# A change to a kernel

A Trainium2 kernel in raw Bass. Each change is traced through the code before it is run; then its result is given, and at the end why.

## The kernel

This version passes the check below. Parts that the changes do not touch are left out, as marked.

~~~python
import math
from contextlib import ExitStack
import concourse.bass as bass
from concourse import mybir
P = 128
ALU = mybir.AluOpType
ACT = mybir.ActivationFunctionType
AX_X = mybir.AxisListType.X
F32 = mybir.dt.float32
F32R = mybir.dt.float32r
BF16 = mybir.dt.bfloat16
FP8 = mybir.dt.float8e4
I32 = mybir.dt.int32
U16 = mybir.dt.uint16
EXP_CAP = 30.0
DEN_FLOOR = 1e-8
MASKED = -1e30
EXPONENT = 0x7F800000
BLOCK = 32
CAPPED_EXP = math.exp(EXP_CAP)
SMALLEST, LARGEST = 2.0 ** -120, 2.0 ** 120
E2M3_MAX, E2M1_MAX = 7.5, 6.0
ROUND_1_BIT = 1.5 * 2.0 ** 22
class Chain:
    def __init__(self, eng, sem, per_turn, turn):
        self.eng, self.sem, self.per_turn, self.turn, self.n = eng, sem, per_turn, turn, 0
    def link(self, ins):
        self.n += 1
        ins.then_inc(self.sem, 1)
        self.eng.wait_ge(self.sem, self.turn * self.per_turn + self.n)
def adaln_attention_ffn(nc, x, fside, cond, w1, u1, w2, u2, w_qkv, w_o, w_gate, w_up, w_down, out):
    B, _, CJ, T = x.shape
    C = CJ * P
    HD = 32
    GROUPS = C // P
    HG = P // HD
    TT = T // P
    F = w_gate.shape[2]
    FJ = F // P
    FC = FJ // 4
    WC = F // 512
    CAUSAL = [T - P * k for k in range(TT)]
    P_AT = [sum(CAUSAL[:k]) for k in range(TT)]
    P_LEN = sum(CAUSAL)
    UNITS = HG * TT
    SCALE = HD ** -0.5
    nc.disable_value_cache = True
    with ExitStack() as ctx:
        def sb(name, shape, dt):
            return ctx.enter_context(nc.sbuf_tensor(name, shape, dt))
        def sem(name):
            return ctx.enter_context(nc.semaphore(name))
        wqkv = sb("wqkv", [P, CJ, 3 * C], F32)
        wo = sb("wo", [P, GROUPS, C], F32)
        gate_q = sb("gate_q", [P, CJ, F], BF16)
        up_q = sb("up_q", [P, CJ, F], BF16)
        down_q = sb("down_q", [P, FJ, C], BF16)
        ident = sb("ident", [P, P], F32)
        identb = sb("identb", [P, P], BF16)
        hide_kq = sb("hide_kq", [P, P], BF16)
        hide_qk = sb("hide_qk", [P, P], BF16)
        ones = sb("ones", [P, HD], F32)
        pick = sb("pick", [P, HG, P], BF16)
        pickf = sb("pickf", [P, HG], F32)
        tf = sb("tf", [P, B], F32)
        tf2 = sb("tf2", [P, B], F32)
# ... lines 67 to 91 left out
        negmax = sb("negmax", [P, 2, TT, HG], F32)
        maxrow = sb("maxrow", [P, 2, T], BF16)
        HT = HG * T
        region_at = (nc.sbuf_base + 31) // 32 * 32
        region = sb("region", [P, 4 * HT + HG * P_LEN], F32)
        def cut(at, n, dt, pattern=None, **sizes):
            v = region[:, at:at + n]
            v = v if dt == F32 else v.bitcast(dt)
            return v.rearrange(pattern, **sizes) if pattern else v
        stacks = nc.alloc_sbuf_tensor_at("stacks", [P, 4, HG, T], F32R, offset=region_at)
        at_stack = [2, 0]
        qs, ks = [stacks[:, a] for a in at_stack], [stacks[:, a + 1] for a in at_stack]
        probs = cut(4 * HT, HG * P_LEN, F32, "p (i t) -> p i t", i=HG)
# ... lines 105 to 121 left out
        bank = [ctx.enter_context(nc.psum_tensor(f"bank{i}", [P, 512], F32)) for i in range(8)]
# ... lines 123 to 154 left out
        qk_low = sem("qk_low")
        stacked = [[sem(f"stacked{s}_{i}") for i in range(HG)] for s in range(2)]
        s_ready = sem("s_ready")
        max_taken = sem("max_taken")
        mt_ready = sem("mt_ready")
        mt_high = sem("mt_high")
        mt_low = sem("mt_low")
        st_ready = sem("st_ready")
        p_ready = sem("p_ready")
        pv_ready = sem("pv_ready")
# ... lines 165 to 169 left out
        xq_ready = sem("xq_ready")
        gu_ready = sem("gu_ready")
        silu_ready = sem("silu_ready")
        inter_ready = sem("inter_ready")
        iq_ready = sem("iq_ready")
        down_ready = sem("down_ready")
        out_ready = sem("out_ready")
        stored = sem("stored")
        WU = 4 * B
        block = ctx.enter_context(nc.Block())
        def landing(n):
            return inter[:, 4 * (n % 4):4 * (n % 4) + 4, :]
        def qk_banks(g):
            return (bank[6:8], bank[4:6], bank[0:2], bank[0:2])[g]
        def unit(b, u):
            return u // CJ % 2 == 0, u % CJ, CJ + b * (2 * CJ) + u
        def fside_tile(b, u):
            return fside[b if type(u) is int and u < CJ else b + 1, :, u % CJ, :]
        @block.sync
        def _(sp):
            sp.sem_inc(out_ready, 1)
            sp.sem_inc(down_ready, 1)
            for t, d in ((condb, cond), (wu[:, 0, :], w1), (wu[:, 1, :], w2), (wu[:, 2, :], u1), (wu[:, 3, :], u2)):
                sp.dma_start(t, d).then_inc(small_in, 16)
            for j in range(2):
                sp.dma_start(kt[:, j, :], fside[0, :, j, :]).then_inc(k_in[j], 16)
            sp.dma_start(h[:, :, :], x[0]).then_inc(h_in, 16)
            sources = [(w, c) for w in (w_gate, w_up) for c in range(WC)]
            for n, (w, c) in enumerate(sources):
                if n >= 4:
                    sp.wait_ge(quartered, n - 3)
                sp.dma_start(landing(n), w[:, :, 512 * c:512 * c + 512]).then_inc(chunk_in[n % 4], 16)
                if n == 3:
                    sp.dma_start(wqkv[:, :, :], w_qkv).then_inc(weights_in, 16)
                    sp.dma_start(wo[:, :, :], w_o).then_inc(weights_in, 16)
                    sp.dma_start(xt[:, :, :], x[0]).then_inc(x_in, 16)
            for c in range(FC):
                n = 2 * WC + c
                sp.wait_ge(quartered, n - 3)
                sp.dma_start(landing(n), w_down[:, 4 * c:4 * c + 4, :]).then_inc(chunk_in[n % 4], 16)
            def stack(b, g):
                s, at = g % 2, at_stack[g % 2]
                sp.wait_ge(qk_low, b * (2 * GROUPS) + 2 * g + 2)
                for i in range(HG):
                    if g >= 2:
                        sp.wait_ge(st_ready, b * (GROUPS * UNITS) + (g - 2) * UNITS + TT * (i + 1))
                    rows = slice(HD * i, HD * i + HD)
                    for r, (q, k) in enumerate(((0, 2), (0, 3), (1, 2), (1, 3))):
                        sp.dma_start(stacks[HD * r:HD * r + HD, at:at + 2, i, :].bitcast(F32),
                                     halves[rows, q:k + 1:k - q, :].bitcast(F32)).then_inc(stacked[s][i], 16)
            def turn(b, more):
                sp.wait_ge(down_ready, 1 + b)
                stack(b, 1)
                for g in range(2, GROUPS):
                    if g == GROUPS - 1 and more:
                        sp.wait_ge(qk_ready, b * (2 * GROUPS) + 2 * GROUPS)
                        sp.dma_start(h[:, :, :], x[b + 1]).then_inc(h_in, 16)
                    stack(b, g)
                if more:
                    sp.wait_ge(iq_ready, b * FC + FC)
                    stack(b + 1, 0)
                for j in range(CJ):
                    sp.wait_ge(out_ready, 1 + b * CJ + j + 1)
                    sp.dma_start(out[b, :, j, :], xt[:, j, :]).then_inc(stored, 16)
                sp.wait_ge(stored, b * (16 * CJ) + 16 * CJ)
                if more:
                    sp.dma_start(xt[:, :, :], x[b + 1]).then_inc(x_in, 16)
            sp.wait_ge(quartered, 2 * WC + 2)
            stack(0, 0)
            sp.wait_ge(quartered, 2 * WC + FC)
            with sp.Fori(0, B - 1) as b:
                turn(b, True)
            turn(B - 1, False)
            sp.wait_ge(weights_in, 32)
        @block.gpsimd
        def _(pool):
            nc.gpsimd.memset(ident[:, :], 0.0).then_inc(made, 1)
            nc.gpsimd.memset(hide_kq[:, :], 0.0).then_inc(made, 1)
            nc.gpsimd.memset(hide_qk[:, :], 0.0).then_inc(made, 1)
            nc.gpsimd.memset(pickf[:, :], 0.0).then_inc(made, 1)
            nc.gpsimd.memset(ones[:, :], 1.0).then_inc(made, 1)
            nc.gpsimd.memset(maxrow[:, :, :], 0.0).then_inc(made, 1)
            pool.wait_ge(made, 6)
            nc.gpsimd.affine_select(out=ident[:, :], in_=ident[:, :], compare_op=ALU.not_equal, fill=1.0,
                                    base=0, pattern=[[-1, P]], channel_multiplier=1).then_inc(made, 1)
            nc.gpsimd.affine_select(out=hide_kq[:, :], in_=hide_kq[:, :], compare_op=ALU.is_ge, fill=MASKED,
                                    base=0, pattern=[[1, P]], channel_multiplier=-1).then_inc(made, 1)
            nc.gpsimd.affine_select(out=hide_qk[:, :], in_=hide_qk[:, :], compare_op=ALU.is_ge, fill=MASKED,
                                    base=0, pattern=[[-1, P]], channel_multiplier=1).then_inc(made, 1)
            nc.gpsimd.affine_select(out=pickf[:, :], in_=pickf[:, :], compare_op=ALU.not_equal, fill=1.0,
                                    base=0, pattern=[[-1, HG]], channel_multiplier=1).then_inc(made, 1)
            pool.wait_ge(made, 10)
            nc.gpsimd.affine_select(out=pickf[:, :], in_=pickf[:, :], compare_op=ALU.not_equal, fill=1.0,
                                    base=-HD, pattern=[[-1, HG]], channel_multiplier=1).then_inc(made, 1)
        @block.scalar
        def _(act):
            def table(n):
                nc.scalar.add_instruction(mybir.InstLoadActFuncSet(name=nc.get_next_instruction_name(), act_func_set_id=n))
            def cap_exp(b, u):
                act.wait_ge(capped, unit(b, u)[2] + 1)
                nc.scalar.activation(ek[:, :], ek[:, :], ACT.Exp).then_inc(ek_ready, 1)
            def weigh(b, u):
                second, j, U = unit(b, u)
                act.wait_ge(k_in[u % 2], (CJ // 2) * 16 + b * (16 * CJ) + 16 * (u // 2) + 16)
                if not (type(U) is int and U == 0):
                    act.wait_ge(summed, U)
                nc.scalar.activation(eu[:, :], kt[:, u % 2, :], ACT.Exp,
                                     bias=wu[:, 2 + second, j:j + 1]).then_inc(eu_ready, 1)
                for f, tile in enumerate((fd, fn)):
                    act.wait_ge(fwd_ready, 2 * U + f + 1)
                    nc.scalar.activation(tile[:, :], tile[:, :], ACT.Copy,
                                         scale=omd2[:, CJ * second + j:CJ * second + j + 1]).then_inc(weighted, 1)
            def reciprocals(b, u, last=2 * CJ):
                U = unit(b, u)[2]
                act.wait_ge(den_ready, U + 1)
                nc.scalar.activation(rec[:, :], den[:, :], ACT.Ln).then_inc(rec_ready, 1)
                act.wait_ge(rec_ready, 2 * U + 1)
                nc.scalar.activation(rec[:, :], rec[:, :], ACT.Exp, scale=-1.0).then_inc(rec_ready, 1)
                if u + 2 < last:
                    act.dma_start(kt[:, u % 2, :], fside_tile(b, u + 2)).then_inc(k_in[u % 2], 16)
            table(6)
            act.wait_ge(small_in, 80)
            nc.scalar.activation(ew[:, :, :], wu[:, 0:2, :], ACT.Exp).then_inc(exp_w, 1)
            act.wait_ge(exp_w, 1)
            nc.scalar.activation(ew[:, :, :], ew[:, :, :], ACT.Exp, scale=-1.0).then_inc(exp_w, 1)
            act.wait_ge(setup, 1)
            nc.scalar.activation(tf[:, :], tf[:, :], ACT.Exp, scale=-1.0).then_inc(exp_w, 1)
            table(0)
            act.wait_ge(h_in, 16)
            nc.scalar.activation(h[:, :, :], h[:, :, :], ACT.Tanh, scale=0.5).then_inc(tanh_ready, 1)
            table(6)
            def halve(n):
                act.wait_ge(chunk_in[n % 4], 16 * (n // 4) + 16)
                high = landing(n).bitcast(U16).rearrange("... (t h) -> ... t h", h=2)[..., 1]
                nc.scalar.activation((q16, q16_2)[n % 2].bitcast(U16), high, ACT.Copy).then_inc(halved, 1)
            cap_exp(-1, CJ)
            halve(0)
# ... lines 307 to 321 left out
            def copy_values(b, first, last):
                for t in range(first, last):
                    act.wait_ge(v_ready, b * TT + t + 1)
                    nc.scalar.activation(v_sb[:, t, :], bank[4 + t % 2][:, :], ACT.Copy).then_inc(v_copied, 1)
            def high_parts(b, g):
                qk_bank = qk_banks(g)
                for s in range(2):
                    act.wait_ge(qk_ready, b * (2 * GROUPS) + 2 * g + s + 1)
                    if s == 0 and not (g == 0 and type(b) is int and b == 0):
                        for head in stacked[(g - 1) % 2]:
                            act.wait_ge(head, b * (STACK_INC * GROUPS // 2) + STACK_INC * ((g + 1) // 2))
                    nc.scalar.activation(halves[:, 2 * s, :], qk_bank[s][:, :], ACT.Copy).then_inc(qk_high, 1)
            def max_high(b, g):
                act.wait_ge(mt_ready, b * GROUPS + g + 1)
                if g >= 2:
                    act.wait_ge(st_ready, b * (GROUPS * UNITS) + (g - 1) * UNITS)
                nc.scalar.activation(maxrow[0:HG, g % 2, :], bank[2][0:HG, :], ACT.Copy).then_inc(mt_high, 1)
            def exps(b, g, first, last):
                for n in range(first, last):
                    i, t = n // TT, n % TT
                    act.wait_ge(st_ready, b * (GROUPS * UNITS) + g * UNITS + n + 1)
                    nc.scalar.activation(probs[:, i, P_AT[t]:P_AT[t] + CAUSAL[t]],
                                         bank[4 + n % 2][:, 0:CAUSAL[t]], ACT.Exp,
                                         scale=SCALE).then_inc(p_ready, 1)
            def sum_reciprocal(b, g):
                act.wait_ge(pv_ready, b * GROUPS + g + 1)
                nc.scalar.activation(rsum[:, :], bank[7][:, :], ACT.Ln).then_inc(rsum_ready, 1)
                act.wait_ge(rsum_ready, b * (2 * GROUPS) + 2 * g + 1)
                nc.scalar.activation(rsum[:, :], rsum[:, :], ACT.Exp, scale=-1.0).then_inc(rsum_ready, 1)
            def turn(b, more):
                last = 2 * CJ + 2 if more else CJ
                scans = 2 * CJ if more else CJ
                weigh(b, 0)
                high_parts(b, 1)
                cap_exp(b, 1)
                reciprocals(b, 0, last)
                weigh(b, 1)
                max_high(b, 0)
                cap_exp(b, 2)
                for g in range(GROUPS):
                    u = 2 * g + 1
                    if g:
                        act.wait_ge(pv_ready, b * GROUPS + g)
                    exps(b, g, 0, 4)
                    if g:
                        sum_reciprocal(b, g - 1)
                    exps(b, g, 4, 6)
                    if g < 2:
                        high_parts(b, g + 2)
                    exps(b, g, 6, 10)
                    if u < scans:
                        reciprocals(b, u, last)
                    exps(b, g, 10, 12)
                    if u + 1 < scans:
                        weigh(b, u + 1)
                    exps(b, g, 12, 14)
                    if u + 2 < scans:
                        cap_exp(b, u + 2)
                    exps(b, g, 14, 16)
                    if g + 1 < GROUPS:
                        max_high(b, g + 1)
                    if u + 1 == CJ and more:
                        table(0)
                        act.wait_ge(h_in, b * 16 + 32)
                        nc.scalar.activation(h[:, :, :], h[:, :, :], ACT.Tanh, scale=0.5).then_inc(tanh_ready, 1)
                        table(6)
                    if u + 1 < scans:
                        reciprocals(b, u + 1, last)
                        weigh(b, u + 2)
                    if u + 3 < scans or (u + 3 == scans + 2 and more):
                        cap_exp(b, u + 3 if u + 3 < scans else scans)
                sum_reciprocal(b, GROUPS - 1)
                if more:
                    copy_values(b + 1, 0, 2)
                table(18)
                for j in range(CJ):
                    act.wait_ge(x2_ready, b * CJ + j + 1)
                    nc.scalar.activation(tanh2[:, j, :], xt[:, j, :], ACT.Tanh, scale=0.5).then_inc(tanh2_ready, 1)
                if more:
                    copy_values(b + 1, 2, TT)
                    high_parts(b + 1, 0)
                for f in range(FJ):
                    act.wait_ge(gu_ready, b * FJ + f + 1)
                    if f >= 2:
                        act.wait_ge(inter_ready, b * FJ + f - 1)
                    nc.scalar.activation(silu[:, f % 2, :], bank[2 * (f % 4)][:, :], ACT.Silu).then_inc(silu_ready, 1)
                if more:
                    table(6)
            copy_values(0, 0, TT)
            high_parts(0, 0)
            with act.Fori(0, B - 1) as b:
                turn(b, True)
            table(6)
            turn(B - 1, False)
        def over(t, n=4):
            return t.rearrange("p (o t) -> p o t", o=1).to_broadcast([P, n, T])
        def carry():
            nc.vector.memset(carrier[:, :], 0.0)
        def exponents(ch, src, dst):
            high = src.bitcast(U16).rearrange("... (t h) -> ... t h", h=2)[..., 1]
            ch.link(nc.vector.tensor_scalar(dst.bitcast(U16), high, 0x7F80, None, ALU.bitwise_and))
        def spread_top(ch, groups):
            step = 1
            while step < groups:
                carry()
                ch.link(nc.vector.stream_shuffle(moved_e.bitcast(F32), top_e.bitcast(F32), [r ^ step for r in range(32)]))
                ch.link(nc.vector.tensor_tensor(top_e, top_e, moved_e, ALU.max))
                step *= 2
        def magnitude(ch, tile, first):
            exponents(ch, tile, top_e if first else tile_e)
            if not first:
                ch.link(nc.vector.tensor_tensor(top_e, top_e, tile_e, ALU.max))
        def act_scales(ch, groups):
            spread_top(ch, groups)
            ch.link(nc.vector.tensor_scalar(top_e, top_e, SMALLEST, LARGEST, ALU.max, ALU.min))
            nc.vector.tensor_scalar(scale_b[:, :], top_e, 16.0, None, ALU.mult)
            ch.link(nc.vector.tensor_scalar(inv.bitcast(U16), top_e.bitcast(U16), -1.0, float(250 << 7), ALU.mult, ALU.add))
        def round_acts(ch, src, dst):
            carry()
            ch.link(nc.vector.tensor_tensor(q8, src, over(inv), ALU.mult, saturate=False))
            carry()
            ch.link(nc.vector.tensor_scalar(q16, q8, E2M3_MAX / 64, -E2M3_MAX / 64, ALU.min, ALU.max))
            return nc.vector.tensor_tensor(dst, q16, over(scale_b), ALU.mult)
        class Lane:
            def __init__(self, dve, sem, q16, pair_e, top_e, moved_e, scale, top, bottom):
                self.dve, self.sem, self.n = dve, sem, 0
                self.q16, self.pair_e, self.top_e, self.moved_e = q16, pair_e, top_e, moved_e
                self.scale, self.top, self.bottom = scale, top, bottom
            def after(self):
                self.dve.wait_ge(self.sem, self.n)
            def step(self, ins):
                self.n += 1
                ins.then_inc(self.sem, 1)
        def top_exponents(lanes, copies):
            for i, l in enumerate(lanes):
                l.dve.wait_ge(halved, copies + i + 1)
                l.step(nc.vector.tensor_scalar(l.q16.bitcast(U16), l.q16.bitcast(U16), 0x7F80, None, ALU.bitwise_and))
            for l in lanes:
                l.after()
                nc.vector.tensor_tensor(l.pair_e, l.q16[:, 0:2, :], l.q16[:, 2:4, :], ALU.max).then_inc(topped, 1)
            for i, l in enumerate(lanes):
                l.dve.wait_ge(topped, copies + i + 1)
                l.step(nc.vector.tensor_tensor(l.top_e, l.pair_e[:, 0, :], l.pair_e[:, 1, :], ALU.max))
# ... lines 465 to 479 left out
        def round_weights(lanes, srcs, dsts, before, of=None):
# ... lines 481 to 497 left out
        def _(dve):
# ... lines 499 to 515 left out
            def batch_constants(part, b, k):
                cols = slice(CJ * part, CJ * part + CJ)
                col = b if type(b) is int else None
                src = decay_all[:, b, cols] if col is not None else decay_all[:, bass.ds(b, 1), cols].rearrange("p o c -> p (o c)")
                g = gain_all[:, b, :] if col is not None else gain_all[:, bass.ds(b, 1), :].rearrange("p o c -> p (o c)")
                nc.vector.tensor_copy(decay[:, cols], src)
                nc.vector.tensor_copy(gain[:, part:part + 1], g).then_inc(consts_set, 1)
                dve.wait_ge(consts_set, k + 1)
                nc.vector.tensor_tensor(omd2[:, cols], decay[:, cols], decay[:, cols], ALU.mult).then_inc(consts_set, 1)
                dve.wait_ge(consts_set, k + 2)
                nc.vector.tensor_scalar(omd2[:, cols], omd2[:, cols], -1.0, 1.0, ALU.mult, ALU.add).then_inc(consts_set, 1)
                dve.wait_ge(consts_set, k + 3)
            def cap(b, u):
                dve.wait_ge(k_in[u % 2], (CJ // 2) * 16 + b * (16 * CJ) + 16 * (u // 2) + 16)
                nc.vector.tensor_scalar(ek[:, :], kt[:, u % 2, :], EXP_CAP, None, ALU.min).then_inc(capped, 1)
            def forward(b, u):
                second, j, U = unit(b, u)
                d = decay[:, CJ * second + j:CJ * second + j + 1]
                dve.wait_ge(ek_ready, U + 1)
                if not (type(U) is int and U == 0):
                    dve.wait_ge(num_ready, U)
                nc.vector.tensor_tensor(ekv[:, :], ek[:, :], kt[:, u % 2, :], ALU.mult).then_inc(ekv_ready, 1)
                nc.vector.tensor_tensor_scan(fd[:, :], d.to_broadcast([P, T]), ek[:, :], 0.0, ALU.mult, ALU.add).then_inc(scanned, 1)
                dve.wait_ge(ekv_ready, U + 1)
                nc.vector.tensor_tensor_scan(fn[:, :], d.to_broadcast([P, T]), ekv[:, :], 0.0, ALU.mult, ALU.add).then_inc(scanned, 1)
                dve.wait_ge(scanned, 2 * U + 1)
                nc.vector.tensor_tensor(ends[:, 0:1], fd[:, T - 1:T], d, ALU.mult).then_inc(fwd_ready, 1)
                dve.wait_ge(scanned, 2 * U + 2)
                nc.vector.tensor_tensor(ends[:, 1:2], fn[:, T - 1:T], d, ALU.mult).then_inc(fwd_ready, 1)
            def backward(b, u):
                second, j, U = unit(b, u)
                d = decay[:, CJ * second + j:CJ * second + j + 1]
                if not (type(U) is int and U == 0):
                    dve.wait_ge(divided, U)
                    if u % (2 * CJ) != CJ:
                        dve.wait_ge(h_ready, b * CJ + CJ + min(u, 2 * CJ) - CJ if u > CJ else b * CJ + CJ)
                for f, (tile, dst) in enumerate(((fd, den), (fn, num))):
                    dve.wait_ge(weighted, 2 * U + f + 1)
                    dve.wait_ge(fwd_ready, 2 * U + f + 1)
                    nc.vector.tensor_tensor_scan(dst[:, ::-1], d.to_broadcast([P, T]), tile[:, ::-1],
                                                 ends[:, f:f + 1], ALU.mult, ALU.add).then_inc(bwd_ready, 1)
            def add_own(b, u):
                U = unit(b, u)[2]
                dve.wait_ge(eu_ready, U + 1)
                nc.vector.scalar_tensor_tensor(ekv[:, :], eu[:, :], CAPPED_EXP, kt[:, u % 2, :], ALU.min, ALU.mult).then_inc(euv_ready, 1)
                dve.wait_ge(bwd_ready, 2 * U + 1)
                nc.vector.scalar_tensor_tensor(den[:, :], eu[:, :], CAPPED_EXP, den[:, :], ALU.min, ALU.add).then_inc(summed, 1)
                dve.wait_ge(euv_ready, U + 1)
                dve.wait_ge(bwd_ready, 2 * U + 2)
                nc.vector.tensor_tensor(num[:, :], num[:, :], ekv[:, :], ALU.add).then_inc(num_ready, 1)
                dve.wait_ge(summed, U + 1)
                nc.vector.tensor_scalar(den[:, :], den[:, :], DEN_FLOOR, None, ALU.max).then_inc(den_ready, 1)
            def finish(b, u):
                second, j, U = unit(b, u)
                dve.wait_ge(rec_ready, 2 * U + 2)
                dve.wait_ge(den_ready, U + 1)
                nc.vector.tensor_tensor(den[:, :], den[:, :], rec[:, :], ALU.mult).then_inc(newton, 1)
                dve.wait_ge(num_ready, U + 1)
                nc.vector.scalar_tensor_tensor(num[:, :], num[:, :], gain[:, second:second + 1], rec[:, :], ALU.mult, ALU.mult).then_inc(newton, 1)
                dve.wait_ge(newton, 2 * U + 2)
                o = ratio2[:, j, :] if second else num[:, :]
                quotient = nc.vector.scalar_tensor_tensor(o, den[:, :], 2.0, num[:, :], ALU.subtract, ALU.mult)
                quotient.then_inc(divided, 1)
                if not second:
                    dve.wait_ge(tanh_ready, 1 + b + 1)
                    dve.wait_ge(divided, U + 1)
                    quotient = nc.vector.scalar_tensor_tensor(h[:, j, :], h[:, j, :], 1.0, num[:, :], ALU.add, ALU.mult)
                    quotient.then_inc(h_ready, 1)
# ... lines 584 to 611 left out
            for l, kept in ((a, inv), (c, c.bottom)):
                l.after()
                l.step(nc.vector.tensor_tensor(l.top_e, l.top_e, kept, ALU.max))
            a.after()
            c.after()
            a.step(nc.vector.tensor_tensor(a.top_e, a.top_e, c.top_e, ALU.max))
            spread_tops([a], BLOCK // FJ)
            round_weights(lanes, [landing(n + 2), landing(n + 3)], [down_q[:, 4 * i:4 * i + 4, :] for i in (2, 3)], n, a)
            for i, l in enumerate(lanes):
                dve.wait_ge(halved, n + 4 + i + 1)
                l.after()
                l.step(nc.vector.tensor_scalar(l.q16.bitcast(U16), l.q16.bitcast(U16), 0x7F80, None, ALU.bitwise_and))
            round_weights(lanes, [landing(n), landing(n + 1)], [down_q[:, 4 * i:4 * i + 4, :] for i in (0, 1)], n + 2, a)
            wq_done.extend(l.n for l in lanes)
            def low_parts(b, g):
                qk_bank = qk_banks(g)
                for s in range(2):
                    dve.wait_ge(qk_high, b * (2 * GROUPS) + 2 * g + s + 1)
                    nc.vector.tensor_tensor(halves[:, 2 * s + 1, :], qk_bank[s][:, :], halves[:, 2 * s, :].bitcast(F32),
                                            ALU.subtract).then_inc(qk_low, 1)
            def maxima(b, g, first, last):
                if g >= 2 and first == 0 and last:
                    dve.wait_ge(mt_ready, b * GROUPS + g - 1)
                for n in range(first, last):
                    i, t = n // TT, n % TT
                    dve.wait_ge(s_ready, b * (GROUPS * UNITS) + g * UNITS + n + 1)
                    nc.vector.tensor_reduce(negmax[:, g % 2, t, i:i + 1], bank[2 + n % 2][:, 0:P * (t + 1)], AX_X,
                                            ALU.max, negate=True).then_inc(max_taken, 1)
            def max_low(b, g):
                dve.wait_ge(mt_high, b * GROUPS + g + 1)
                nc.vector.tensor_tensor(maxrow[HD:HD + HG, g % 2, :], bank[2][0:HG, :], maxrow[0:HG, g % 2, :],
                                        ALU.subtract).then_inc(mt_low, 1)
            def normalise(b, g):
                G = b * GROUPS + g
                dve.wait_ge(rsum_ready, b * (2 * GROUPS) + 2 * g + 2)
                nc.vector.tensor_tensor(attn[:, g, :], bank[7][:, :], rsum[:, :], ALU.mult).then_inc(refined, 1)
                dve.wait_ge(refined, 2 * G + 1)
                nc.vector.scalar_tensor_tensor(rsum[:, :], attn[:, g, :], 2.0, rsum[:, :], ALU.subtract, ALU.mult).then_inc(refined, 1)
                dve.wait_ge(refined, 2 * G + 2)
                nc.vector.scalar_tensor_tensor(attn[:, g, :], bank[6][:, :], -1.0, rsum[:, :], ALU.mult, ALU.mult).then_inc(normed, 1)
            def turn(b, more):
                scans = 2 * CJ if more else CJ
                batch_constants(1, b, b * 6 + 3)
                maxima(b, 0, 0, 3)
                forward(b, 0)
                maxima(b, 0, 3, 6)
                low_parts(b, 1)
                cap(b, 1)
                maxima(b, 0, 6, 8)
                backward(b, 0)
                maxima(b, 0, 8, 11)
                add_own(b, 0)
                maxima(b, 0, 11, 14)
                forward(b, 1)
                maxima(b, 0, 14, 16)
                finish(b, 0)
                max_low(b, 0)
                cap(b, 2)
                for g in range(GROUPS):
                    u = 2 * g + 1
                    nxt = UNITS if g + 1 < GROUPS else 0
                    maxima(b, g + 1, 0, min(nxt, 3))
                    if u < scans:
                        backward(b, u)
                    maxima(b, g + 1, 3, min(nxt, 5))
                    if u < scans:
                        add_own(b, u)
                    maxima(b, g + 1, 5, min(nxt, 7))
                    if g < 2:
                        low_parts(b, g + 2)
                    maxima(b, g + 1, 7, min(nxt, 9))
                    if g:
                        normalise(b, g - 1)
                    if u + 1 == CJ and more:
                        batch_constants(0, b + 1, b * 6 + 6)
                    maxima(b, g + 1, 9, min(nxt, 11))
                    if u + 1 < scans:
                        forward(b, u + 1)
                    maxima(b, g + 1, 11, min(nxt, 13))
                    if u < scans:
                        finish(b, u)
                    if u + 2 < scans:
                        cap(b, u + 2)
                    maxima(b, g + 1, 13, min(nxt, 16))
                    if u + 1 < scans:
                        backward(b, u + 1)
                    if g + 1 < GROUPS:
                        max_low(b, g + 1)
                    if u + 1 < scans:
                        add_own(b, u + 1)
                        forward(b, u + 2)
                        finish(b, u + 1)
                    if u + 3 < scans or (u + 3 == scans + 2 and more):
                        cap(b, u + 3 if u + 3 < scans else scans)
                normalise(b, GROUPS - 1)
                qc = Chain(dve, quant, QUANT_STEPS, b)
                def join(j):
                    dve.wait_ge(tanh2_ready, b * CJ + j + 1)
                    dve.wait_ge(divided, CJ + b * (2 * CJ) + CJ)
                    qc.link(nc.vector.scalar_tensor_tensor(ratio2[:, j, :], tanh2[:, j, :], 1.0, ratio2[:, j, :], ALU.add, ALU.mult))
                    magnitude(qc, ratio2[:, j, :], j == 0)
                dve.wait_ge(x_in, b * 16 + 16)
                for j in range(CJ):
                    dve.wait_ge(proj_ready, b * CJ + j + 1)
                    nc.vector.tensor_tensor(xt[:, j, :], bank[j][:, :], xt[:, j, :], ALU.add).then_inc(x2_ready, 1)
                    if j:
                        join(j - 1)
# ... lines 719 to 723 left out
                for f in range(FJ):
                    dve.wait_ge(silu_ready, b * FJ + f + 1)
                    nc.vector.tensor_tensor(inter[:, f, :], bank[2 * (f % 4) + 1][:, :], silu[:, f % 2, :],
                                            ALU.mult).then_inc(inter_ready, 1)
                    dve.wait_ge(inter_ready, b * FJ + f + 1)
                    magnitude(qc, inter[:, f, :], f == 0)
                act_scales(qc, BLOCK // FJ)
                for c in range(FC):
                    round_acts(qc, inter[:, 4 * c:4 * c + 4, :], inter_q[:, 4 * c:4 * c + 4, :]).then_inc(iq_ready, 1)
                assert qc.n == QUANT_STEPS, qc.n
                for j in range(CJ):
                    dve.wait_ge(down_ready, b + 2)
                    nc.vector.tensor_tensor(xt[:, j, :], bank[j][:, :], xt[:, j, :], ALU.add).then_inc(out_ready, 1)
            low_parts(0, 0)
            with dve.Fori(0, B - 1) as b:
                turn(b, True)
            turn(B - 1, False)
        @block.tensor
        def _(pe):
            def project_values(b, first, last):
                pe.wait_ge(h_ready, b * CJ + CJ)
                for t in range(first, last):
                    if t >= 2:
                        pe.wait_ge(v_copied, b * TT + t - 1)
                    for j in range(CJ):
                        mm = nc.tensor.matmul(bank[4 + t % 2][:, :], h[:, j, P * t:P * t + P], wqkv[:, j, 2 * C:3 * C],
                                              start=(j == 0), stop=(j == CJ - 1))
                    mm.then_inc(v_ready, 1)
            def project_qk(b, g, s, first=0, last=CJ):
                if s == 0 and g == 3:
                    pe.wait_ge(qk_low, b * (2 * GROUPS) + 2 * g)
                for j in range(first, last):
                    mm = nc.tensor.matmul(qk_banks(g)[s][:, :], wqkv[:, j, C * s + P * g:C * s + P * g + P], h[:, j, :],
                                          start=(j == 0), stop=(j == CJ - 1))
                if last == CJ:
                    mm.then_inc(qk_ready, 1)
            def scores(b, g, n):
                s, i, t = g % 2, n // TT, n % TT
                if t == 0:
                    pe.wait_ge(stacked[s][i], b * (STACK_INC * GROUPS // 2) + STACK_INC * (g // 2 + 1))
                if g > 0 or n >= 2:
                    pe.wait_ge(max_taken, b * (GROUPS * UNITS) + g * UNITS + n - 1)
                o = bank[2 + n % 2]
                nc.tensor.matmul(o[:, 0:P * (t + 1)], qs[s][:, i, P * t:P * t + P], ks[s][:, i, 0:P * (t + 1)],
                                 start=True, stop=False)
                nc.tensor.matmul(o[:, P * t:P * t + P], identb[:, :], hide_qk[:, :],
                                 start=False, stop=True).then_inc(s_ready, 1)
            def transpose_maxima(b, g):
                pe.wait_ge(max_taken, b * (GROUPS * UNITS) + (g + 1) * UNITS)
                for t in range(TT):
                    mm = nc.tensor.transpose(bank[2][0:HG, P * t:P * t + P], negmax[:, g % 2, t, :], ident[:, :])
                mm.then_inc(mt_ready, 1)
            def scores_by_key(b, g, n):
                s, i, t = g % 2, n // TT, n % TT
                if n == 0:
                    pe.wait_ge(mt_low, b * GROUPS + g + 1)
                    if g == 0:
                        pe.wait_ge(qk_low, b * (2 * GROUPS) + 4)
                if g > 0 or n >= 2:
                    pe.wait_ge(p_ready, b * (GROUPS * UNITS) + g * UNITS + n - 1)
                o = bank[4 + n % 2][:, 0:CAUSAL[t]]
                nc.tensor.matmul(o, ks[s][:, i, P * t:P * t + P], qs[s][:, i, P * t:T], start=True, stop=False)
                nc.tensor.matmul(o, pick[:, i, :], maxrow[:, s, P * t:T], start=False, stop=False)
                nc.tensor.matmul(o[:, 0:P], identb[:, :], hide_kq[:, :], start=False, stop=True).then_inc(st_ready, 1)
            def weigh_values(b, g):
                if g >= 1:
                    pe.wait_ge(normed, b * GROUPS + g)
                pe.wait_ge(p_ready, b * (GROUPS * UNITS) + g * UNITS + UNITS)
                for t in range(TT):
                    for o, sums in ((bank[6], False), (bank[7], True)):
                        for i in range(HG):
                            w = ones[:, :] if sums else v_sb[:, t, (HG * g + i) * HD:(HG * g + i + 1) * HD]
                            mm = nc.tensor.matmul(o[HD * i:HD * i + HD, P * t:T], w,
                                                  probs[:, i, P_AT[t]:P_AT[t] + CAUSAL[t]],
                                                  start=(t == 0), stop=(t == TT - 1), tile_position=(0, HD * i))
                mm.then_inc(pv_ready, 1)
            def turn(b, more):
                pe.wait_ge(out_ready, 1 + b * CJ)
                for n in range(UNITS):
                    scores(b, 0, n)
                    if 3 <= n < 3 + 2 * CJ:
                        project_qk(b, 2, (n - 3) // CJ, (n - 3) % CJ, (n - 3) % CJ + 1)
                transpose_maxima(b, 0)
                for g in range(GROUPS):
                    for n in range(UNITS):
                        scores_by_key(b, g, n)
                        if g + 1 < GROUPS:
                            scores(b, g + 1, n)
                        if g == 1 and n in (2, 6):
                            project_qk(b, 3, n // 4)
                    if g + 1 < GROUPS:
                        transpose_maxima(b, g + 1)
                    weigh_values(b, g)
                if more:
                    project_values(b + 1, 0, 2)
                pe.wait_ge(normed, b * GROUPS + GROUPS)
                for j in range(CJ):
                    for g in range(GROUPS):
                        mm = nc.tensor.matmul(bank[j][:, :], wo[:, g, P * j:P * j + P], attn[:, g, :],
                                              start=(g == 0), stop=(g == GROUPS - 1))
                    mm.then_inc(proj_ready, 1)
                if more:
                    project_values(b + 1, 2, TT)
                    for s in range(2):
                        project_qk(b + 1, 0, s)
                for steps, done in zip(wq_steps, wq_done):
                    pe.wait_ge(steps, done)
                pe.wait_ge(xq_ready, b + 1)
                for f in range(FJ):
                    if f == 2 and more:
                        pe.wait_ge(v_copied, b * TT + 2 * TT)
                    if f == 3 and more:
                        pe.wait_ge(qk_low, b * (2 * GROUPS) + 2 * GROUPS + 2)
                    if f >= 4:
                        pe.wait_ge(inter_ready, b * FJ + f - 3)
                    for o, w in ((0, gate_q), (1, up_q)):
                        for j in range(CJ):
                            mm = nc.tensor.matmul(bank[2 * (f % 4) + o][:, :], w[:, j, P * f:P * f + P], xq[:, j, :],
                                                  start=(j == 0), stop=(j == CJ - 1))
                    mm.then_inc(gu_ready, 1)
                pe.wait_ge(inter_ready, b * FJ + FJ)
                if more:
                    for s in range(2):
                        project_qk(b + 1, 1, s)
                for f in range(FJ):
                    if f % 4 == 0:
                        pe.wait_ge(iq_ready, b * FC + f // 4 + 1)
                    for j in range(CJ):
                        mm = nc.tensor.matmul(bank[j][:, :], down_q[:, f, P * j:P * j + P], inter_q[:, f, :],
                                              start=(f == 0), stop=(f == FJ - 1))
                mm.then_inc(down_ready, 1)
            pe.wait_ge(setup, SETUP_STEPS)
            pe.wait_ge(weights_in, 32)
            project_values(0, 0, TT)
            for g in range(2):
                if g == 1:
                    pe.wait_ge(v_copied, TT)
                for s in range(2):
                    project_qk(0, g, s)
# ... lines 863 to 865 left out
SETUP_STEPS = 6
QUANT_STEPS = 64
STACK_INC = 4 * 16
def kernel(**inputs):
# ... lines 870 to 873 left out
    B, T, C = a["x"].shape
    F = a["L0_ffn_w_gate"].shape[0]
    J, FJ = C // P, F // P
# ... lines 877 to 893 left out
    args = [nc.dram_tensor(f"in_{n}", v.shape, mybir.dt.from_np(v.dtype), kind="ExternalInput").ap() for n, v in arrays.items()]
    result = nc.dram_tensor("out_0", (B, P, J, T), F32, kind="ExternalOutput").ap()
# ... lines 896 to 902 left out
~~~

## The check

Each version is built for the chip and then run in the instruction-level simulator with its race detector on. The run must end, and the outputs must be finite and agree with the reference within bounds. A version can fail by a data race, a semaphore race, a deadlock, NaN or inf, wrong values, a read of memory that it has not written, or a refusal by the build. The simulator fills memory that was never written with NaN and refuses most reads of bytes that still belong to an earlier tile. The race detector takes semaphore waits and drains, with what follows from them, as order. Queue order serves between TensorE's matmuls and transposes, except in the row-tile case below; on another engine it does not order a compute instruction's write after an earlier compute instruction's read, whatever the distance. It also counts as data races, when nothing orders them, two engines on one PSUM bank and 32-partition quadrant, reads included; two matmuls from different row tiles of one tiling mode into one bank and quadrant; and two Pool instructions in which different Q7 cores both read or both write the same 16 partitions, the cores being counted from each operand's start partition. A wait on an engine's compute instruction covers its earlier compute instructions. Most reads of SBUF or PSUM bytes last written under another tensor's name are refused, padding included.

## Change 1, to the kernel above

~~~diff
--- before.py
+++ after.py
@@ -42,7 +42,12 @@
     CAUSAL = [T - P * k for k in range(TT)]
     P_AT = [sum(CAUSAL[:k]) for k in range(TT)]
     P_LEN = sum(CAUSAL)
-    UNITS = HG * TT
+    BY_QUERY = ([(TT - 1, (0,)), (TT - 2, (0,)), (TT - 1, (1,)), (TT - 2, (1,)), (1, (0, 1)),
+                 (TT - 1, (2,)), (TT - 2, (2,)), (TT - 1, (3,)), (TT - 2, (3,)), (1, (2, 3)), (0, (0, 1, 2, 3))])
+    BY_KEY = ([(3, (0, 1, 2, 3)), (2, (0, 1)), (0, (0,)), (1, (0,)), (0, (1,)), (1, (1,)),
+               (2, (2, 3)), (0, (2,)), (1, (2,)), (0, (3,)), (1, (3,))])
+    UNITS = len(BY_QUERY)
+    assert TT == 4 and HG == 4 and len(BY_KEY) == UNITS
     SCALE = HD ** -0.5
     nc.disable_value_cache = True
     with ExitStack() as ctx:
@@ -179,6 +184,10 @@
         block = ctx.enter_context(nc.Block())
         def landing(n):
             return inter[:, 4 * (n % 4):4 * (n % 4) + 4, :]
+        def by_head(bank, heads, width):
+            return bank[:, 0:len(heads) * width].rearrange("p (i t) -> p i t", i=len(heads))
+        def max_bank(g):
+            return bank[2 + (g + UNITS - 1) % 2]
         def qk_banks(g):
             return (bank[6:8], bank[4:6], bank[0:2], bank[0:2])[g]
         def unit(b, u):
@@ -212,7 +221,8 @@
                 sp.wait_ge(qk_low, b * (2 * GROUPS) + 2 * g + 2)
                 for i in range(HG):
                     if g >= 2:
-                        sp.wait_ge(st_ready, b * (GROUPS * UNITS) + (g - 2) * UNITS + TT * (i + 1))
+                        read = max(n for n, (_, heads) in enumerate(BY_KEY) if i in heads) + 1
+                        sp.wait_ge(st_ready, b * (GROUPS * UNITS) + (g - 2) * UNITS + read)
                     rows = slice(HD * i, HD * i + HD)
                     for r, (q, k) in enumerate(((0, 2), (0, 3), (1, 2), (1, 3))):
                         sp.dma_start(stacks[HD * r:HD * r + HD, at:at + 2, i, :].bitcast(F32),
@@ -335,13 +345,13 @@
                 act.wait_ge(mt_ready, b * GROUPS + g + 1)
                 if g >= 2:
                     act.wait_ge(st_ready, b * (GROUPS * UNITS) + (g - 1) * UNITS)
-                nc.scalar.activation(maxrow[0:HG, g % 2, :], bank[2][0:HG, :], ACT.Copy).then_inc(mt_high, 1)
+                nc.scalar.activation(maxrow[0:HG, g % 2, :], max_bank(g)[0:HG, :], ACT.Copy).then_inc(mt_high, 1)
             def exps(b, g, first, last):
                 for n in range(first, last):
-                    i, t = n // TT, n % TT
+                    t, heads = BY_KEY[n]
                     act.wait_ge(st_ready, b * (GROUPS * UNITS) + g * UNITS + n + 1)
-                    nc.scalar.activation(probs[:, i, P_AT[t]:P_AT[t] + CAUSAL[t]],
-                                         bank[4 + n % 2][:, 0:CAUSAL[t]], ACT.Exp,
+                    nc.scalar.activation(probs[:, heads[0]:heads[-1] + 1, P_AT[t]:P_AT[t] + CAUSAL[t]],
+                                         by_head(bank[4 + (g + n) % 2], heads, CAUSAL[t]), ACT.Exp,
                                          scale=SCALE).then_inc(p_ready, 1)
             def sum_reciprocal(b, g):
                 act.wait_ge(pv_ready, b * GROUPS + g + 1)
@@ -362,22 +372,22 @@
                     u = 2 * g + 1
                     if g:
                         act.wait_ge(pv_ready, b * GROUPS + g)
-                    exps(b, g, 0, 4)
+                    exps(b, g, 0, 3)
                     if g:
                         sum_reciprocal(b, g - 1)
-                    exps(b, g, 4, 6)
+                    exps(b, g, 3, 4)
                     if g < 2:
                         high_parts(b, g + 2)
-                    exps(b, g, 6, 10)
+                    exps(b, g, 4, 7)
                     if u < scans:
                         reciprocals(b, u, last)
-                    exps(b, g, 10, 12)
+                    exps(b, g, 7, 8)
                     if u + 1 < scans:
                         weigh(b, u + 1)
-                    exps(b, g, 12, 14)
+                    exps(b, g, 8, 9)
                     if u + 2 < scans:
                         cap_exp(b, u + 2)
-                    exps(b, g, 14, 16)
+                    exps(b, g, 9, 11)
                     if g + 1 < GROUPS:
                         max_high(b, g + 1)
                     if u + 1 == CJ and more:
@@ -633,13 +643,14 @@
                 if g >= 2 and first == 0 and last:
                     dve.wait_ge(mt_ready, b * GROUPS + g - 1)
                 for n in range(first, last):
-                    i, t = n // TT, n % TT
+                    t, heads = BY_QUERY[n]
                     dve.wait_ge(s_ready, b * (GROUPS * UNITS) + g * UNITS + n + 1)
-                    nc.vector.tensor_reduce(negmax[:, g % 2, t, i:i + 1], bank[2 + n % 2][:, 0:P * (t + 1)], AX_X,
+                    nc.vector.tensor_reduce(negmax[:, g % 2, t, heads[0]:heads[-1] + 1],
+                                            by_head(bank[2 + (g + n) % 2], heads, P * (t + 1)), AX_X,
                                             ALU.max, negate=True).then_inc(max_taken, 1)
             def max_low(b, g):
                 dve.wait_ge(mt_high, b * GROUPS + g + 1)
-                nc.vector.tensor_tensor(maxrow[HD:HD + HG, g % 2, :], bank[2][0:HG, :], maxrow[0:HG, g % 2, :],
+                nc.vector.tensor_tensor(maxrow[HD:HD + HG, g % 2, :], max_bank(g)[0:HG, :], maxrow[0:HG, g % 2, :],
                                         ALU.subtract).then_inc(mt_low, 1)
             def normalise(b, g):
                 G = b * GROUPS + g
@@ -652,47 +663,47 @@
             def turn(b, more):
                 scans = 2 * CJ if more else CJ
                 batch_constants(1, b, b * 6 + 3)
-                maxima(b, 0, 0, 3)
+                maxima(b, 0, 0, 2)
                 forward(b, 0)
-                maxima(b, 0, 3, 6)
+                maxima(b, 0, 2, 4)
                 low_parts(b, 1)
                 cap(b, 1)
-                maxima(b, 0, 6, 8)
+                maxima(b, 0, 4, 5)
                 backward(b, 0)
-                maxima(b, 0, 8, 11)
+                maxima(b, 0, 5, 7)
                 add_own(b, 0)
-                maxima(b, 0, 11, 14)
+                maxima(b, 0, 7, 9)
                 forward(b, 1)
-                maxima(b, 0, 14, 16)
+                maxima(b, 0, 9, 11)
                 finish(b, 0)
                 max_low(b, 0)
                 cap(b, 2)
                 for g in range(GROUPS):
                     u = 2 * g + 1
                     nxt = UNITS if g + 1 < GROUPS else 0
-                    maxima(b, g + 1, 0, min(nxt, 3))
+                    maxima(b, g + 1, 0, min(nxt, 2))
                     if u < scans:
                         backward(b, u)
-                    maxima(b, g + 1, 3, min(nxt, 5))
+                    maxima(b, g + 1, 2, min(nxt, 3))
                     if u < scans:
                         add_own(b, u)
-                    maxima(b, g + 1, 5, min(nxt, 7))
+                    maxima(b, g + 1, 3, min(nxt, 5))
                     if g < 2:
                         low_parts(b, g + 2)
-                    maxima(b, g + 1, 7, min(nxt, 9))
+                    maxima(b, g + 1, 5, min(nxt, 6))
                     if g:
                         normalise(b, g - 1)
                     if u + 1 == CJ and more:
                         batch_constants(0, b + 1, b * 6 + 6)
-                    maxima(b, g + 1, 9, min(nxt, 11))
+                    maxima(b, g + 1, 6, min(nxt, 7))
                     if u + 1 < scans:
                         forward(b, u + 1)
-                    maxima(b, g + 1, 11, min(nxt, 13))
+                    maxima(b, g + 1, 7, min(nxt, 9))
                     if u < scans:
                         finish(b, u)
                     if u + 2 < scans:
                         cap(b, u + 2)
-                    maxima(b, g + 1, 13, min(nxt, 16))
+                    maxima(b, g + 1, 9, min(nxt, 11))
                     if u + 1 < scans:
                         backward(b, u + 1)
                     if g + 1 < GROUPS:
@@ -758,33 +769,36 @@
                 if last == CJ:
                     mm.then_inc(qk_ready, 1)
             def scores(b, g, n):
-                s, i, t = g % 2, n // TT, n % TT
-                if t == 0:
-                    pe.wait_ge(stacked[s][i], b * (STACK_INC * GROUPS // 2) + STACK_INC * (g // 2 + 1))
+                s, (t, heads) = g % 2, BY_QUERY[n]
+                for i in heads:
+                    if all(i not in earlier for _, earlier in BY_QUERY[:n]):
+                        pe.wait_ge(stacked[s][i], b * (STACK_INC * GROUPS // 2) + STACK_INC * (g // 2 + 1))
                 if g > 0 or n >= 2:
                     pe.wait_ge(max_taken, b * (GROUPS * UNITS) + g * UNITS + n - 1)
-                o = bank[2 + n % 2]
-                nc.tensor.matmul(o[:, 0:P * (t + 1)], qs[s][:, i, P * t:P * t + P], ks[s][:, i, 0:P * (t + 1)],
-                                 start=True, stop=False)
-                nc.tensor.matmul(o[:, P * t:P * t + P], identb[:, :], hide_qk[:, :],
-                                 start=False, stop=True).then_inc(s_ready, 1)
+                for k, i in enumerate(heads):
+                    o = by_head(bank[2 + (g + n) % 2], heads, P * (t + 1))[:, k, :]
+                    nc.tensor.matmul(o, qs[s][:, i, P * t:P * t + P], ks[s][:, i, 0:P * (t + 1)], start=True, stop=False)
+                    mm = nc.tensor.matmul(o[:, P * t:P * t + P], identb[:, :], hide_qk[:, :], start=False, stop=True)
+                mm.then_inc(s_ready, 1)
             def transpose_maxima(b, g):
                 pe.wait_ge(max_taken, b * (GROUPS * UNITS) + (g + 1) * UNITS)
                 for t in range(TT):
-                    mm = nc.tensor.transpose(bank[2][0:HG, P * t:P * t + P], negmax[:, g % 2, t, :], ident[:, :])
+                    mm = nc.tensor.transpose(max_bank(g)[0:HG, P * t:P * t + P], negmax[:, g % 2, t, :], ident[:, :])
                 mm.then_inc(mt_ready, 1)
             def scores_by_key(b, g, n):
-                s, i, t = g % 2, n // TT, n % TT
+                s, (t, heads) = g % 2, BY_KEY[n]
                 if n == 0:
                     pe.wait_ge(mt_low, b * GROUPS + g + 1)
                     if g == 0:
                         pe.wait_ge(qk_low, b * (2 * GROUPS) + 4)
                 if g > 0 or n >= 2:
                     pe.wait_ge(p_ready, b * (GROUPS * UNITS) + g * UNITS + n - 1)
-                o = bank[4 + n % 2][:, 0:CAUSAL[t]]
-                nc.tensor.matmul(o, ks[s][:, i, P * t:P * t + P], qs[s][:, i, P * t:T], start=True, stop=False)
-                nc.tensor.matmul(o, pick[:, i, :], maxrow[:, s, P * t:T], start=False, stop=False)
-                nc.tensor.matmul(o[:, 0:P], identb[:, :], hide_kq[:, :], start=False, stop=True).then_inc(st_ready, 1)
+                for k, i in enumerate(heads):
+                    o = by_head(bank[4 + (g + n) % 2], heads, CAUSAL[t])[:, k, :]
+                    nc.tensor.matmul(o, ks[s][:, i, P * t:P * t + P], qs[s][:, i, P * t:T], start=True, stop=False)
+                    nc.tensor.matmul(o, pick[:, i, :], maxrow[:, s, P * t:T], start=False, stop=False)
+                    mm = nc.tensor.matmul(o[:, 0:P], identb[:, :], hide_kq[:, :], start=False, stop=True)
+                mm.then_inc(st_ready, 1)
             def weigh_values(b, g):
                 if g >= 1:
                     pe.wait_ge(normed, b * GROUPS + g)
@@ -801,8 +815,8 @@
                 pe.wait_ge(out_ready, 1 + b * CJ)
                 for n in range(UNITS):
                     scores(b, 0, n)
-                    if 3 <= n < 3 + 2 * CJ:
-                        project_qk(b, 2, (n - 3) // CJ, (n - 3) % CJ, (n - 3) % CJ + 1)
+                    if 2 <= n < 2 + 2 * CJ:
+                        project_qk(b, 2, (n - 2) // CJ, (n - 2) % CJ, (n - 2) % CJ + 1)
                 transpose_maxima(b, 0)
                 for g in range(GROUPS):
                     for n in range(UNITS):
~~~

### Trace

**Step 1. Hunks in order.**
- Setup: `UNITS` goes from 16 to 11, with tables `BY_QUERY` and `BY_KEY`.
- Helpers: `by_head` views a PSUM bank as [P, heads, width]; `max_bank(g)` picks bank 2 or 3.
- `stack`: the `st_ready` threshold becomes `read`, per head.
- `max_high`, `exps`: banks 2/3 and `bank[4 + (g + n) % 2]`; `probs` is written for several heads.
- ACT `turn`: exps split 0-3, 3-4, 4-7, 7-8, 8-9, 9-11.
- `maxima`, `max_low`: multi-head `negmax` writes, alternating bank, `max_bank`.
- DVE `turn`: maxima split 2, 3, 5, 6, 7, 9, 11 inside the g loop.
- PE `scores`, `scores_by_key`: head loops, one increment per unit; `transpose_maxima`: `max_bank`.
- PE `turn`: `project_qk(b, 2, ...)` at n = 2..9. The line `if g == 1 and n in (2, 6)` is not touched.

**Step 2. Shapes.** TT = 4 gives T = 512. `bank[j]` for each j, with the four-way `qk_banks`, gives CJ = GROUPS = 4. BY_QUERY widths are 512, 384, 2×256 and 4×128. BY_KEY widths are 4×128, 2×256, 512 and 384. Each fits one bank of 512 fp32. Both tables have 11 rows and cover all 16 (t, head) pairs. The reduce maps [P, n, w] to [P, n], which matches the `negmax` slice. The exp input [P, n, w] matches the `probs` slice, and VectorE and ScalarE may read PSUM.

**Step 3. Do several `start=True` matmuls in one bank destroy a sum?** For unit 4, head 0 runs start and then the mask with stop; only then does head 1 start. The Trainium skill's PSUM page says a first_mm matmul clears bits over the bank but not data. Head 0 is already complete, and head 1's mask adds on columns whose bits head 1 has just set. The three-matmul groups by key behave the same way. The values survive.

**Step 4. Bank rotation.** The global index is 11g + n, with parity (g + n) % 2; a batch has 44 units, which is even. The unit at index N waits `max_taken` ≥ N − 1, so index N − 2, the last user of its bank, has been read. For g = 1, n = 0 the wait is 10, index 9 used bank 3, and unit 11 uses bank 3. `p_ready` works alike for banks 4 and 5.

**Step 5. `max_bank`.** For g = 0 it is bank 2, the bank of unit 10. The transposes wait for `max_taken` 11. The next write there is `scores(b, 1, 1)`, behind `scores_by_key(b, 0, 0)`, which waits on `mt_low` 1. That follows both the ACT copy and the DVE subtraction, so the bank is not overwritten early. For g = 1 the bank is 3, with the same gate at `mt_low` 2.

**Step 6. Stack reuse.** `read` is 4, 6, 9, 11 for heads 0 to 3, the last BY_KEY row holding each plus one. The `scores` reads of that group come earlier on PE and are covered by the wait. In `scores`, the first-use waits fall at n = 0, 2, 5 and 7, so every head is awaited before its first read. `maxrow` keeps its reuse threshold in terms of `UNITS`, and `negmax` keeps its wait on `mt_ready`.

**Step 7. Are the engines' interleavings still free of cycles for g = 0?** `project_qk(b, 2, ...)` makes 8 calls at n = 2..9, within range(11), and raises `qk_ready` to 6. ACT runs exps 0..3 and then `high_parts(b, 2)`, whose values exist already. DVE runs 5 maxima of group 1; the fifth needs `scores(b, 1, 4)`, behind `scores_by_key(b, 0, 4)`, which needs `p_ready` 3. ACT has done 4. `forward(b, 2)` sits after 7 maxima. The seventh needs `scores_by_key(b, 0, 6)`, so `p_ready` 5, while ACT goes to 7 before `reciprocals` and then to 8 before `weigh(b, 2)`. `cap(b, 3)` comes after 9 maxima; the ninth needs `scores_by_key(b, 0, 8)`, `p_ready` 7, and ACT has reached 8. Group 0 gets through.

**Step 8. Group 1, b = 0: can `project_qk(b, 3, 1)` be reached?** ACT at g = 1 runs `exps(b, g, 0, 3)`, `sum_reciprocal(b, 0)`, `exps(b, g, 3, 4)` and then `high_parts(b, 3)`. `p_ready` then stands at 11 + 4 = 15. In `high_parts`, s = 0 waits `qk_ready` ≥ 2·3 + 0 + 1 = 7, supplied by PE at n = 2. The s = 1 pass waits `qk_ready` ≥ 8.

The count is 2 + 2 + 2 for groups 0 to 2, then 7 at n = 2. The eighth increment comes only from `project_qk(b, 3, 6 // 4)`, after `scores_by_key(b, 1, 6)` in PE's program.

**Step 9. What does PE need at n = 6?** `pe.wait_ge(p_ready, b * (GROUPS * UNITS) + g * UNITS + n - 1)` gives 11 + 6 − 1 = 16. ACT has issued 15. The sixteenth increment belongs to exp n = 4 of group 1, in `exps(b, g, 4, 7)`, after `high_parts`. At n = 5 the wait is 15, so PE gets that far and then stops. The old code had 16 + 6 = 22 exps against a need of 16 + 5 = 21 and passed. The new split leaves one too few.

**Step 10. Does anything break the cycle?** `p_ready` is incremented only in `exps`, and `qk_ready` for group 3 only on PE. Engine program order fixes both sides, and later instructions cannot execute past a sequencer wait. ACT waits on PE's n = 6, and PE's n = 6 waits on ACT's n = 4. DVE also stops: `low_parts(b, 3)` waits for `qk_high` 8. No schedule avoids it.

**Step 11. Remaining places.** `project_qk(b, 3, 0)` waits `qk_low` 6, supplied by `low_parts(b, 2)` at g = 0, so the first of the two calls is fine. In DVE, five maxima of group 2 give `max_taken` 27, which even `scores(b, 2, 6)` would accept (22 + 5), so the blockage is on the exp side alone. Parts of both `turn` preambles are left out, but the lines deciding this cycle are printed.

**Step 12. Weighing.** Bank rotation, accumulation groups, stack reuse and shapes close. The one fault is the cycle in the first batch's group 1, certain on every schedule, and no race was found ahead of it. The forecast is that the run stops with ACT waiting for `qk_ready` 8 and PE for `p_ready` 16.

Verdict before the run: it deadlocks (chance of passing: 3 in 100).

### Result

The version deadlocked.

~~~text
DeadlockException: Deadlock detected!
simulate(): machine quiescent with 19 timeline(s) still parked — deadlock:
  Core 0: ACT waits for PE, PE waits for ACT.
  The program has branches, so an instruction said to be still to come may never run.
  Core 0: ACT is stuck at I-963 (Activation, kernel.py:343): qk_ready (Sem140) is 7 and must be >= 8. PE I-5651 (Matmult, kernel.py:767) adds 1 on each pass of its loop, and PE is stuck in that loop at I-6107; 11 more instructions would add to it.
  Core 0: 
~~~

## Trying a fix

Steps 8 to 10 found this cycle. ACT's I-963 is the s = 1 copy of `high_parts(b, 3)`, with `qk_ready` 7 against 8. PE's I-6107 is likely the n = 6 wait, `p_ready` 15 against 16, ahead of `project_qk(b, 3, 1)`.

~~~diff
--- before.py
+++ after.py
@@ -824,5 +824,5 @@
                         if g + 1 < GROUPS:
                             scores(b, g + 1, n)
-                        if g == 1 and n in (2, 6):
+                        if g == 1 and n in (2, 4):
                             project_qk(b, 3, n // 4)
                     if g + 1 < GROUPS:
~~~

At n = 4 PE needs `p_ready` 14, and ACT has supplied 15; `scores(b, 2, 4)` needs `max_taken` 25, and DVE reaches 27 before `low_parts(b, 3)`. So `qk_ready` 8 arrives. Both projections stay behind `qk_low` 6, which protects banks 0 and 1, and 4 // 4 still selects s = 1. The later waits of group 1 and the groups after it close on paper; the remaining risk is a second fault in left-out lines or later batches. Chance of passing: 88 in 100.

The patched version passed the check.

The run confirms that the ACT–PE cycle is gone and that no later fault shows in the simulator; the patched version was not run on a chip. The patch cures the fault and adds no wait: the second projection only moves two units earlier on PE, and every part of the regrouping stays. Widening `exps(b, g, 3, 4)` to reach 5 was another place to mend; no run tested it. Each hunk alone remains unproven.

## Why change 1 failed

The rule comes from the code: an engine goes past a wait only when the count is reached, and in this cycle each count has one source. ACT's exps made before `high_parts(b, 3)` must therefore cover PE's need up to the last `project_qk(b, 3, ...)`. The old margin, 22 against 21, protected these lines. A chip's sequencers would block likewise (not run); the Trainium skill's page on debugging hangs lists unsatisfiable semaphore waits as a cause of hangs.

The trace in hindsight. Steps 8 and 9 decided it. Recounted, both hold, as do the `read` values 4, 6, 9, 11 of step 6 and the 27 of step 11. One side remark of step 11 needs care, that parts of both `turn` preambles are left out. It holds for code that runs before the turns, such as lines 307 to 321 on ACT, but not for the opening lines of a `turn`: the ACT and PE `turn`s are printed whole, and the DVE `turn` lacks only lines 719 to 723, after its group loop. The argument does not rest on it. Step 2 infers TT, CJ and GROUPS from the assert and bank indexing, since the input shapes are left out. The patched version changes only the point of the second projection and passes, so in the simulator the bank rotation, the head-packed banks and the stack thresholds of steps 3 to 6 hold too.

To carry over. When units are regrouped and one engine's interleaving is renumbered, recheck every hard-coded loop index on the other engines: compare the exps ACT has made before each blocking wait with the count PE needs to reach the instruction that satisfies it.
